# Edge stage: one radial-MLP scratch buffer per half, and tensor-product weight matmuls issued earlier in the edge loop

A Trainium2 kernel in raw Bass, reviewed for correctness before it was run.

## The reference

~~~python
import numpy as np
import jax
import jax.numpy as jnp
def _softmax(x, axis=-1):
    return jax.nn.softmax(x, axis=axis)
def _gelu(x):
    return jax.nn.gelu(x, approximate=True)
def _silu(x):
    return jax.nn.silu(x)
def _sigmoid(x):
    return jax.nn.sigmoid(x)
def _layernorm(x, axis=-1, eps=1e-05):
    m = jnp.mean(x, axis=axis, keepdims=True)
    v = jnp.var(x, axis=axis, keepdims=True)
    return (x - m) / jnp.sqrt(v + eps)
def _scatter_add(tgt, idx, src, axis=0):
    return tgt.at[idx].add(src)
def _segment_sum(src, seg, n):
    return jax.ops.segment_sum(src, seg, n)
kernel_name = 'mk_gnn_ffn_d2_gnn_r8_e14cd6'
def setup_inputs(seed: int=0):
    np.random.seed(seed)
    _w = jnp.asarray
    def _rec_inputs():
        import jax
        import jax.numpy as jnp
        _gk = jax.random.key(seed)
        x = 1.508e-05 + 1 * jax.random.normal(jax.random.fold_in(_gk, 1), (1250, 512), jnp.float32)
        src = jax.random.randint(jax.random.fold_in(_gk, 2), (40000,), 0, 1250, jnp.int32)
        dst = jax.random.randint(jax.random.fold_in(_gk, 3), (40000,), 0, 1250, jnp.int32)
        _o = jnp.argsort(dst, stable=True)
        src = src[_o]
        dst = dst[_o]
        edge_attr_4 = 0.00171547 + 0.999346 * jax.random.normal(jax.random.fold_in(_gk, 11), (40000, 4), jnp.float32)
        edge_attr_8 = 0.000126197 + 0.999763 * jax.random.normal(jax.random.fold_in(_gk, 12), (40000, 8), jnp.float32)
        return (x, src, dst, edge_attr_4, edge_attr_8)
    x, src, dst, edge_attr_4, edge_attr_8 = _rec_inputs()
    def _L0_gnn_setup():
        import jax, jax.numpy as jnp
        import numpy as np
        N_FRAMES = 16384
        D_FEAT = 512
        N_SHOTS = 256
        SHOT_LEN = N_FRAMES // N_SHOTS
        key = jax.random.key(seed)
        x = jax.random.normal(key, (N_FRAMES, D_FEAT), dtype=jnp.float32)
        starts = jnp.arange(N_SHOTS, dtype=jnp.int64) * SHOT_LEN
        ends = starts + (SHOT_LEN - 1)
        graph = jnp.stack([starts, ends], axis=1)
        return {'input': x, 'graph': graph}
    _L0_gnn_all = _L0_gnn_setup()
    _L0_gnn_in = {k: v for k, v in _L0_gnn_all.items() if k in ()}
    del _L0_gnn_all
    def _L0_ffn_setup():
        import jax, jax.numpy as jnp
        import numpy as np
        NUM_EXPERTS = 8
        TOP_K = 2
        key = jax.random.key(seed)
        ks = jax.random.split(key, 5)
        B, T, D, H, E = (8, 512, 512, 1536, NUM_EXPERTS)
        scale = 0.02
        x = jax.random.normal(ks[0], (B, T, D), dtype=jnp.float32)
        gate_w = jax.random.normal(ks[1], (E, D), dtype=jnp.float32) * scale
        w1 = jax.random.normal(ks[2], (E, H, D), dtype=jnp.float32) * scale
        w3 = jax.random.normal(ks[3], (E, H, D), dtype=jnp.float32) * scale
        w2 = jax.random.normal(ks[4], (E, D, H), dtype=jnp.float32) * scale
        return {'x': x, 'gate_w': gate_w, 'w1': w1, 'w3': w3, 'w2': w2}
    _L0_ffn_all = _L0_ffn_setup()
    _L0_ffn_in = {k: v for k, v in _L0_ffn_all.items() if k in ('gate_w', 'w1', 'w3', 'w2')}
    del _L0_ffn_all
    def _L1_gnn_setup():
        import jax, jax.numpy as jnp
        import numpy as np
        MUL = 128
        N_NODES = 1250
        N_EDGES = 20000
        R_BASIS = 8
        HIDDEN = 64
        W_NUMEL = 4 * MUL
        SQRT3 = 3.0 ** 0.5
        SILU_2MOM = 1.679177
        AVG_NUM_NEIGHBORS = 10.0
        def _lin_irreps(x0, x1, W0, W1):
            y0 = x0 @ W0 / jnp.sqrt(jnp.float32(W0.shape[0]))
            y1 = jnp.einsum('num,uv->nvm', x1, W1) / jnp.sqrt(jnp.float32(W1.shape[0]))
            return (y0, y1)
        def _forward(node_feats, edge_attrs, edge_feats, edge_index, W_up0, W_up1, W_mlp1, W_mlp2, W_mlp3, W_mlp4, W_out0, W_out1):
            num_nodes = node_feats.shape[0]
            sender, receiver = (edge_index[0], edge_index[1])
            x0 = node_feats[:, :MUL]
            x1 = node_feats[:, MUL:].reshape(num_nodes, MUL, 3)
            x0, x1 = _lin_irreps(x0, x1, W_up0, W_up1)
            h = edge_feats
            for W in (W_mlp1, W_mlp2, W_mlp3):
                h = SILU_2MOM * jax.nn.silu(h @ W / jnp.sqrt(jnp.float32(W.shape[0])))
            tpw = h @ W_mlp4 / jnp.sqrt(jnp.float32(W_mlp4.shape[0]))
            w1, w2, w3, w4 = jnp.split(tpw, 4, axis=-1)
            s0 = x0[sender]
            s1 = x1[sender]
            y0 = edge_attrs[:, 0:1]
            y1 = edge_attrs[:, 1:4]
            p1 = w1 * s0 * y0
            p2 = (w2 * s0)[:, :, None] * y1[:, None, :]
            p3 = w3[:, :, None] * s1 * y0[:, None, :]
            p4 = w4 * jnp.einsum('eum,em->eu', s1, y1) / SQRT3
            m0 = jnp.concatenate([p1, p4], axis=-1)
            m1 = jnp.concatenate([p2, p3], axis=1)
            msg0 = jax.ops.segment_sum(m0, receiver, num_segments=num_nodes)
            msg1 = jax.ops.segment_sum(m1, receiver, num_segments=num_nodes)
            o0, o1 = _lin_irreps(msg0, msg1, W_out0, W_out1)
            out = jnp.concatenate([o0, o1.reshape(num_nodes, 3 * MUL)], axis=-1)
            return out / AVG_NUM_NEIGHBORS
        key = jax.random.key(seed)
        ks = jax.random.split(key, 12)
        rn = lambda k, s: jax.random.normal(k, s, dtype=jnp.float32)
        return {'node_feats': rn(ks[0], (N_NODES, 4 * MUL)), 'edge_attrs': rn(ks[1], (N_EDGES, 4)), 'edge_feats': rn(ks[2], (N_EDGES, R_BASIS)), 'edge_index': jax.random.randint(ks[3], (2, N_EDGES), 0, N_NODES), 'W_up0': rn(ks[4], (MUL, MUL)), 'W_up1': rn(ks[5], (MUL, MUL)), 'W_mlp1': rn(ks[6], (R_BASIS, HIDDEN)), 'W_mlp2': rn(ks[7], (HIDDEN, HIDDEN)), 'W_mlp3': rn(ks[8], (HIDDEN, HIDDEN)), 'W_mlp4': rn(ks[9], (HIDDEN, W_NUMEL)), 'W_out0': rn(ks[10], (2 * MUL, MUL)), 'W_out1': rn(ks[11], (2 * MUL, MUL))}
    _L1_gnn_all = _L1_gnn_setup()
    _L1_gnn_in = {k: v for k, v in _L1_gnn_all.items() if k in ('W_up0', 'W_up1', 'W_mlp1', 'W_mlp2', 'W_mlp3', 'W_mlp4', 'W_out0', 'W_out1')}
    del _L1_gnn_all
    def _L1_ffn_setup():
        import jax, jax.numpy as jnp
        import numpy as np
        NUM_EXPERTS = 8
        TOP_K = 2
        key = jax.random.key(seed)
        k0, k1, k2, k3, k4 = jax.random.split(key, 5)
        sl, bs, hs, ffn = (256, 2, 512, 256)
        T = sl * bs
        x = jax.random.normal(k0, (sl, bs, hs), jnp.float32)
        expert_weights = jax.random.uniform(k1, (T, TOP_K), jnp.float32)
        expert_indices = jax.random.randint(k2, (T, TOP_K), 0, NUM_EXPERTS)
        w1 = jax.random.normal(k3, (NUM_EXPERTS, hs, ffn), jnp.float32) * hs ** (-0.5)
        w2 = jax.random.normal(k4, (NUM_EXPERTS, ffn, hs), jnp.float32) * ffn ** (-0.5)
        return dict(x=x, expert_weights=expert_weights, expert_indices=expert_indices, w1=w1, w2=w2)
    _L1_ffn_all = _L1_ffn_setup()
    _L1_ffn_in = {k: v for k, v in _L1_ffn_all.items() if k in ('expert_weights', 'expert_indices', 'w1', 'w2')}
    del _L1_ffn_all
    return {'x': x, 'src': src, 'dst': dst, 'edge_attr_4': edge_attr_4, 'edge_attr_8': edge_attr_8, 'L0_ffn_gate_w': _L0_ffn_in['gate_w'], 'L0_ffn_w1': _L0_ffn_in['w1'], 'L0_ffn_w3': _L0_ffn_in['w3'], 'L0_ffn_w2': _L0_ffn_in['w2'], 'L1_gnn_W_up0': _L1_gnn_in['W_up0'], 'L1_gnn_W_up1': _L1_gnn_in['W_up1'], 'L1_gnn_W_mlp1': _L1_gnn_in['W_mlp1'], 'L1_gnn_W_mlp2': _L1_gnn_in['W_mlp2'], 'L1_gnn_W_mlp3': _L1_gnn_in['W_mlp3'], 'L1_gnn_W_mlp4': _L1_gnn_in['W_mlp4'], 'L1_gnn_W_out0': _L1_gnn_in['W_out0'], 'L1_gnn_W_out1': _L1_gnn_in['W_out1'], 'L1_ffn_expert_weights': _L1_ffn_in['expert_weights'], 'L1_ffn_expert_indices': _L1_ffn_in['expert_indices'], 'L1_ffn_w1': _L1_ffn_in['w1'], 'L1_ffn_w2': _L1_ffn_in['w2']}
def reference(x, src, dst, edge_attr_4, edge_attr_8, L0_ffn_gate_w, L0_ffn_w1, L0_ffn_w3, L0_ffn_w2, L1_gnn_W_up0, L1_gnn_W_up1, L1_gnn_W_mlp1, L1_gnn_W_mlp2, L1_gnn_W_mlp3, L1_gnn_W_mlp4, L1_gnn_W_out0, L1_gnn_W_out1, L1_ffn_expert_weights, L1_ffn_expert_indices, L1_ffn_w1, L1_ffn_w2):
    import jax
    import jax.numpy as jnp
    def _L0_gnn_ref(input, graph):
        import jax, jax.numpy as jnp
        import numpy as np
        N_FRAMES = 16384
        D_FEAT = 512
        N_SHOTS = 256
        SHOT_LEN = N_FRAMES // N_SHOTS
        n = input.shape[0]
        s = graph.shape[0]
        starts = graph[:, 0]
        counts = (graph[:, 1] - graph[:, 0] + 1).astype(input.dtype)
        seg_ids = jnp.searchsorted(starts, jnp.arange(n), side='right') - 1
        sums = jax.ops.segment_sum(input, seg_ids, num_segments=s)
        means = sums / counts[:, None]
        return means[seg_ids]
    def _L0_ffn_ref(x, gate_w, w1, w3, w2):
        import jax, jax.numpy as jnp
        import numpy as np
        NUM_EXPERTS = 8
        TOP_K = 2
        B, T, D = x.shape
        E = gate_w.shape[0]
        xf = x.reshape(-1, D)
        N = xf.shape[0]
        gate_logits = xf @ gate_w.T
        weights, indices = jax.lax.top_k(gate_logits, TOP_K)
        weights = jax.nn.softmax(weights, axis=-1)
        combine = jnp.zeros((N, E), dtype=xf.dtype).at[jnp.arange(N)[:, None], indices].add(weights)
        out = jnp.zeros_like(xf)
        for e in range(E):
            h = jax.nn.silu(xf @ w1[e].T) * (xf @ w3[e].T)
            y = h @ w2[e].T
            out = out + combine[:, e:e + 1] * y
        return out.reshape(B, T, D)
    def _L1_gnn_ref(node_feats, edge_attrs, edge_feats, edge_index, W_up0, W_up1, W_mlp1, W_mlp2, W_mlp3, W_mlp4, W_out0, W_out1):
        import jax, jax.numpy as jnp
        import numpy as np
        MUL = 128
        N_NODES = 1250
        N_EDGES = 20000
        R_BASIS = 8
        HIDDEN = 64
        W_NUMEL = 4 * MUL
        SQRT3 = 3.0 ** 0.5
        SILU_2MOM = 1.679177
        AVG_NUM_NEIGHBORS = 10.0
        def _lin_irreps(x0, x1, W0, W1):
            y0 = x0 @ W0 / jnp.sqrt(jnp.float32(W0.shape[0]))
            y1 = jnp.einsum('num,uv->nvm', x1, W1) / jnp.sqrt(jnp.float32(W1.shape[0]))
            return (y0, y1)
        def _forward(node_feats, edge_attrs, edge_feats, edge_index, W_up0, W_up1, W_mlp1, W_mlp2, W_mlp3, W_mlp4, W_out0, W_out1):
            num_nodes = node_feats.shape[0]
            sender, receiver = (edge_index[0], edge_index[1])
            x0 = node_feats[:, :MUL]
            x1 = node_feats[:, MUL:].reshape(num_nodes, MUL, 3)
            x0, x1 = _lin_irreps(x0, x1, W_up0, W_up1)
            h = edge_feats
            for W in (W_mlp1, W_mlp2, W_mlp3):
                h = SILU_2MOM * jax.nn.silu(h @ W / jnp.sqrt(jnp.float32(W.shape[0])))
            tpw = h @ W_mlp4 / jnp.sqrt(jnp.float32(W_mlp4.shape[0]))
            w1, w2, w3, w4 = jnp.split(tpw, 4, axis=-1)
            s0 = x0[sender]
            s1 = x1[sender]
            y0 = edge_attrs[:, 0:1]
            y1 = edge_attrs[:, 1:4]
            p1 = w1 * s0 * y0
            p2 = (w2 * s0)[:, :, None] * y1[:, None, :]
            p3 = w3[:, :, None] * s1 * y0[:, None, :]
            p4 = w4 * jnp.einsum('eum,em->eu', s1, y1) / SQRT3
            m0 = jnp.concatenate([p1, p4], axis=-1)
            m1 = jnp.concatenate([p2, p3], axis=1)
            msg0 = jax.ops.segment_sum(m0, receiver, num_segments=num_nodes)
            msg1 = jax.ops.segment_sum(m1, receiver, num_segments=num_nodes)
            o0, o1 = _lin_irreps(msg0, msg1, W_out0, W_out1)
            out = jnp.concatenate([o0, o1.reshape(num_nodes, 3 * MUL)], axis=-1)
            return out / AVG_NUM_NEIGHBORS
        return _forward(node_feats, edge_attrs, edge_feats, edge_index, W_up0, W_up1, W_mlp1, W_mlp2, W_mlp3, W_mlp4, W_out0, W_out1)
    def _L1_ffn_ref(x, expert_weights, expert_indices, w1, w2):
        import jax, jax.numpy as jnp
        import numpy as np
        NUM_EXPERTS = 8
        TOP_K = 2
        in_shape = x.shape
        hs = in_shape[-1]
        x_flat = x.reshape(-1, hs)
        T = x_flat.shape[0]
        flat_ids = expert_indices.reshape(-1)
        order = jnp.argsort(flat_ids)
        bin_ids = flat_ids[order]
        token_ids = order // TOP_K
        xg = x_flat[token_ids]
        y = jnp.zeros_like(xg)
        for e in range(NUM_EXPERTS):
            h = jax.nn.gelu(xg @ w1[e], approximate=False)
            y = jnp.where((bin_ids == e)[:, None], h @ w2[e], y)
        w = expert_weights.reshape(-1)[order][:, None]
        out = jnp.zeros((T, hs), x.dtype).at[token_ids].add(w * y)
        return out.reshape(in_shape)
    edge_index = jnp.stack([src, dst])
    edge_index_t = jnp.stack([src, dst], axis=1)
    x = x + _L0_gnn_ref(_layernorm(x, axis=-1), edge_index_t)
    x = x + _L0_ffn_ref(_layernorm(x, axis=-1)[None], L0_ffn_gate_w, L0_ffn_w1, L0_ffn_w3, L0_ffn_w2)[0]
    x = x + _L1_gnn_ref(_layernorm(x, axis=-1), edge_attr_4, edge_attr_8, edge_index, L1_gnn_W_up0, L1_gnn_W_up1, L1_gnn_W_mlp1, L1_gnn_W_mlp2, L1_gnn_W_mlp3, L1_gnn_W_mlp4, L1_gnn_W_out0, L1_gnn_W_out1)
    x = x + _L1_ffn_ref(_layernorm(x, axis=-1)[None], L1_ffn_expert_weights, L1_ffn_expert_indices, L1_ffn_w1, L1_ffn_w2)[0]
    return x
_drawn_inputs = setup_inputs
def setup_inputs(seed=0):
    import zlib
    import numpy as np
    out = dict(_drawn_inputs(seed))
    spreads = {}
    factors = {}
    for name, (base, spread) in spreads.items():
        noise = np.random.default_rng([zlib.crc32(name.encode()), seed]).standard_normal(out[name].shape)
        drawn = base * np.exp(spread * noise) if base else spread * noise
        out[name] = jnp.asarray(drawn.astype(out[name].dtype))
    for name, factor in factors.items():
        out[name] = (out[name] * factor).astype(out[name].dtype)
    return out
~~~

## The kernel before

This version passed the check below.

Parts that the change does not touch are left out, as marked.

~~~python
from contextlib import ExitStack
import numpy as np
import concourse.bass as bass
from concourse import mybir
F32 = mybir.dt.float32
I32 = mybir.dt.int32
F32R = mybir.dt.float32r
BF16 = mybir.dt.bfloat16
ALU = mybir.AluOpType
ACT = mybir.ActivationFunctionType
AX = mybir.AxisListType
N, D = 1250, 512
NP, NT = 128, 10
NPAD = NP * NT
NE, EP, EJ = 40000, 125, 320
SEARCH_LEVELS = 16
TOP = 7
LEAVES = 2 ** (SEARCH_LEVELS - TOP)
E0, H0 = 8, 1536
TILE = 128
FT = (2 * N - E0) // TILE + E0
HB = H0 // 512
WN, NW = 64, NPAD // 64
GT = 1
GROUP = GT * TILE
NG = (NE - NW) // GROUP + NW
BT = 8
NTILE = NG * GT
NB = -(-NTILE // BT)
NREC = NB * BT
SLOTS = NREC * TILE
assert SLOTS * NREC < 2 ** 24
REC = 16
MUL, HID = 128, 64
SILU_2MOM = 1.679177
T1, E1, H1 = 512, 8, 256
BIG = float(2 ** 20)
ARENA = 42700
ZONE = HB * (4096 + 2048)
SKIP = 2 ** 20
# ... lines 41 to 52 left out
CONSTS = dict(ident=128, ones=128, before=128, node=NPAD, node_col=NT, valid=NT, right=TOP, left=TOP,
              part=1, sub512=1)
def constants():
    p = np.arange(128)[:, None]
    sub = (p >> (TOP - 1 - np.arange(TOP)[None])) & 1
    c = dict(ident=np.eye(128), ones=np.ones((128, 128)), before=p < p.T,
             node=np.broadcast_to(np.arange(NPAD), (128, NPAD)), node_col=p + NP * np.arange(NT)[None],
             valid=p + NP * np.arange(NT)[None] < N,
# ... lines 61 to 108 left out
def program(nc, consts, x, anc, sub, leaf_table, src, dst, ea4, ea8, gate, w13, w2, w_up, w_mlp1, w_mlp23,
            w_mlp4, w_out, ew, ei, v1, v2, out):
    ctx = ExitStack()
    with ctx:
        n_sem = [0]
        def sem(name):
            n_sem[0] += 1
            return ctx.enter_context(nc.semaphore(f"{name}_{n_sem[0]}"))
        def done(name):
            return Done(sem(name))
        def dram(name, shape, dt=F32):
            return nc.dram_tensor(name, shape, dt, kind="Internal").ap()
        def some(*tokens):
            return [v for v in tokens if v is not None]
        PE, V, A, G, S = (Lane(lambda s, n=n: sem(f"{n}_{s}")) for n in ("pe", "dve", "act", "pool", "sp"))
# ... lines 124 to 126 left out
        arena = ctx.enter_context(nc.sbuf_tensor("arena", [128, ARENA], F32))
        phase = [ExitStack()]
        ctx.callback(lambda: phase[0].close())
        def phase_tensor(name, words, dt=F32):
            return phase[0].enter_context(nc.sbuf_tensor(name, [128, words], dt))[:, :]
# ... lines 132 to 147 left out
        banks = [ctx.enter_context(nc.psum_tensor(f"bank{i}", [128, 512], F32)) for i in range(8)]
# ... lines 149 to 221 left out
        PAUSE = 7
# ... lines 223 to 307 left out
        def layer_norm(blocks=range(NT)):
            q = mv.rearrange("p (t c) -> p t c", c=2)
            b = slice(blocks[0], blocks[-1] + 1)
            c = V("tensor_scalar", out=eps_v[:, b], in0=q[:, b, 1], scalar1=1e-5, scalar2=None, op0=ALU.add)
            a = A("activation", c, out=nt_[:, b], in_=eps_v[:, b], func=ACT.Sqrt)
            V("reciprocal", a, out=rstd[:, b], in_=nt_[:, b])
            V("tensor_tensor", out=nt_[:, b], in0=rstd[:, b], in1=rstd[:, b], op=ALU.mult)
# ... lines 315 to 341 left out
        V("tensor_copy", out=subf, in_=sub_i.bitcast(I32))
        low, high = [find(LEAVES) for _ in range(2)], [find(LEAVES) for _ in range(2)]
        V("tensor_copy", out=low[0][:, 0:1], in_=lo_p)
        V("tensor_copy", out=high[0][:, 0:1], in_=hi_p)
        for lv in range(SEARCH_LEVELS - TOP):
            n = 2 ** lv
            a, b = lv % 2, 1 - lv % 2
            v = subf[:, n - 1:2 * n - 1]
            nl, nh = (z[b][:, 0:2 * n].rearrange("p (n s) -> p n s", s=2) for z in (low, high))
            V("tensor_copy", out=nl[:, :, 0], in_=low[a][:, 0:n])
            V("tensor_tensor", out=nl[:, :, 1], in0=low[a][:, 0:n], in1=v, op=ALU.max)
            V("tensor_tensor", out=nh[:, :, 0], in0=high[a][:, 0:n], in1=v, op=ALU.min)
            V("tensor_copy", out=nh[:, :, 1], in_=high[a][:, 0:n])
        f = (SEARCH_LEVELS - TOP) % 2
        key = find(LEAVES)
        V("tensor_tensor", out=key, in0=low[f], in1=high[f], op=ALU.is_ge)
        key_done = V("scalar_tensor_tensor", out=key, in0=key, scalar=2 * BIG, in1=low[f], op0=ALU.mult,
                     op1=ALU.add)
# ... lines 360 to 419 left out
        def turn(t):
            tr, block = turn_ln(t, normed[t])
            turned[t % 2] = A("activation", tr, out=lnT[:, :, t * NP:(t + 1) * NP], in_=block, func=ACT.Copy)
        turn(0)
        for t in range(NT):
# ... lines 425 to 483 left out
        c = V("tensor_tensor", out=first, in0=top2, in1=top1, op=ALU.subtract)
        a = A("activation", c, out=top2, in_=first, func=ACT.Exp)
        V("tensor_scalar", a, out=first, in0=top2, scalar1=1.0, scalar2=None, op0=ALU.add)
        V("reciprocal", out=wt[0], in_=first)
# ... lines 488 to 537 left out
        def load_rows(i):
            came[i] = S.dma(d_in[i % 2], rows_sent, picked, lnT_done, *some(xin_free[i % 2]), out=xin[i % 2],
                            in_=ws[i * TILE:(i + 1) * TILE])
        def split_turned(tr, free, bank, out):
            high = A("activation", tr, *some(free), out=out[:, 0], in_=bank, func=ACT.Copy)
            return V("tensor_tensor", high, out=out[:, 1], in0=bank, in1=out[:, 0].bitcast(F32), op=ALU.subtract)
        def turn_rows(i):
            s = i % 2
# ... lines 546 to 558 left out
        CHUNKS = [("up", b, k) for b in range(HB) for k in range(4)] + [("down", b, k) for b in range(HB)
                                                                         for k in (0, 2)]
        def split_weights(n):
# ... lines 562 to 567 left out
            part_high[n] = A("activation", up_in[b] if kind == "up" else dn_in[b], *some(part_free[s]),
                             out=part[s][:, 0], in_=src, func=ACT.Copy)
            part_low[n] = V("tensor_tensor", part_high[n], out=part[s][:, 1], in0=src,
                            in1=part[s][:, 0].bitcast(F32), op=ALU.subtract)
# ... lines 572 to 588 left out
        def project_up(i, b):
            q = b % 2
            pair = [banks[2 + 2 * q + c] for c in range(2)]
            for k in range(4):
                n = i * len(CHUNKS) + b * 4 + k
                split_weights(n + 2)
                st = xT[i % 2][:, :, k * 128:(k + 1) * 128]
                mm = in_parts(n, [(pair[c], st, c, k == 0, k == 3) for c in range(2)], xt[i], *some(up_free[q]))
            sl = A("activation", mm, *some(sil_free[q]), out=sil[q], in_=pair[0][:, :], func=ACT.Silu)
            xT_free[i % 2] = mm
            return lambda: make_hidden(b, q, pair, mm, sl)
        def make_hidden(b, q, pair, mm, sl):
            sil_free[q] = up_free[q] = h_made[b] = V(
                "tensor_tensor", mm, sl, *some(hid_free[b]), out=hid[:, b * 512:(b + 1) * 512], in0=pair[1][:, :],
                in1=sil[q], op=ALU.mult)
        def project_down(i, b):
            for kk in range(2):
                n = i * len(CHUNKS) + 4 * HB + 2 * b + kk
                split_weights(n + 2)
                mm = in_parts(n, [(banks[7], hT[b % 2][:, :, (2 * kk + h) * 128:(2 * kk + h + 1) * 128], h,
                                   b + kk + h == 0, b == HB - 1 and kk + h == 2) for h in range(2)],
                              h_turned[b], *some(y_read))
            hT_free[b % 2] = mm
            return mm
        e_w = [carve(2048, edge_at + 2048 * i) for i in range(2)]
        d_second = [done(f"w_second{i}") for i in range(2)]
        def load_second(e, *free):
            S.dma(d_second[e % 2], *free, out=e_w[e % 2][:, 0:1024], in_=v1[e])
            return S.dma(d_second[e % 2], *free, out=e_w[e % 2][:, 1024:2048], in_=v2[e])
        d_rec = done("records")
        assert FT * 14 >= EJ
        load_rows(0)
        load_rows(1)
        d_late = done("late_weights")
        late = zone_of(lnT_at + 3584, 1536)
        wup_sb, m23_sb, m4_sb, wo_sb = late(2 * MUL), late(256), late(512), late(512)
        for sb, w in ((wup_sb, w_up), (m23_sb, w_mlp23), (m4_sb, w_mlp4), (wo_sb, w_out)):
            ready_late = S.dma(d_late, lnT_read, out=sb, in_=w)
        turn_rows(0)
        split_weights(0)
        split_weights(1)
        for i in range(FT):
            h_made, h_turned = [None] * HB, [None] * HB
            if i > 0 and i + 1 < FT:
                load_rows(i + 1)
            project_up(i, 0)()
            project_up(i, 1)()
            turn_hidden(0)
            project_up(i, 2)()
            turn_hidden(1)
            if i + 1 < FT:
                turn_rows(i + 1)
            project_down(i, 0)
            turn_hidden(2)
            project_down(i, 1)
            mm = project_down(i, 2)
            y_read = A("activation", mm, *some(yo_free[i % 2]), out=yo[i % 2], in_=banks[7][:, :], func=ACT.Copy)
            yo_free[i % 2] = S.dma(d_out[i % 2], y_read, out=ys[i * TILE:(i + 1) * TILE], in_=yo[i % 2])
            scatter_edges(14)
        experts_read = [mm, V.last, A.last]
        scattered = (d_scatter.sem, d_scatter.count)
        next_phase()
        recs = phase_tensor("records", NREC * REC).rearrange("p (s c) -> p s c", c=REC)
        act3 = [[phase_tensor(f"hidden{r}{h}", 512, F32R) for h in range(2)] for r in range(2)]
        m4_high, m4_low = phase_tensor("w_mlp4_high", 512, F32R), phase_tensor("w_mlp4_low", 512, F32R)
        yz = zone_of(zone, ZONE)
        yg = [yz(512) for i in range(2 * NT)]
        d_yg = [done(f"pick{i}") for i in range(2 * NT)]
        yg_in = []
        for t in range(NT):
            for kk in range(2):
                i, r = 2 * t + kk, rows(t)
                yg_in.append(G.dma(d_yg[i], *yo_free, *experts_read, out=yg[i][:r], out_offset=None, in_=ys,
                                   in_offset=bass.IndirectOffsetOnAxis(ap=pair_i[kk][:r, t:t + 1], axis=0)))
        recs_in = S.dma(d_rec, scattered, *experts_read, yg_in[-1], out=recs,
                        in_=sorted_edges.rearrange("(p s) c -> p s c", p=128))
        second_in = [load_second(e, scattered) for e in range(2)]
        def combine(t):
            for kk in range(2):
                i, r = 2 * t + kk, rows(t)
                c = V("scalar_tensor_tensor", yg_in[i], weights_known, V.last, out=xs[:r, t], in0=yg[i][:r],
                      scalar=wt[kk][:r, t:t + 1], in1=xs[:r, t], op0=ALU.mult, op1=ALU.add)
            return c
        stage("node")
        normed = []
        for half in (range(0, NT // 2), range(NT // 2, NT)):
            for t in half:
                block_stats(t, combine(t))
            normed += layer_norm(half)
        table = dram("node_table", [N, 4 * MUL])
        d_tab = [done(f"table{i}") for i in range(4)]
        nz = zone_of(zone + 12000, ZONE - 12000)
        nT = [nz(512) for _ in range(2)]
        table_rows = [nz(512) for _ in range(4)]
        copied, sent, nT_free, rows_made = [None] * 2, [None] * 4, [None] * 2, [None] * 2
        def turn_node(t):
            s = t % 2
            for k in range(4):
                piece = (ln[:, t, 0:MUL] if k == 0 else
                         ln[:, t, MUL:].rearrange("p (u m) -> p m u", m=3)[:, k - 1])
                tr = PE("transpose", normed[t], *some(copied[s]), out=banks[s][:, k * 128:(k + 1) * 128], in_=piece,
                        identity=ident)
            copied[s] = A("activation", tr, *some(nT_free[s]), out=nT[s], in_=banks[s][:, :], func=ACT.Copy)
        senders = carve(NTILE, lnT_at + NB * 64).bitcast(I32)
        V("tensor_copy", recs_in, out=senders, in_=recs[:, :NTILE, 0].bitcast(I32))
        rv = recs[:, :NTILE].rearrange("p (g s) c -> p g s c", g=NG)
        rel = V("tensor_tensor", known["groups"], out=rv[:, :, :, 1], in0=rv[:, :, :, 1],
                in1=g_first.unsqueeze(2).to_broadcast([128, NG, GT]), op=ALU.subtract)
        feat = carve(NB * 64, lnT_at).rearrange("p (r k h c) -> p r k h c", r=NB, k=4, h=2)
        for h in range(2):
            packed = V("tensor_copy", out=feat[:, :, :, h],
                       in_=recs.rearrange("p (r k h) c -> p r k h c", r=NB, h=2)[:, :, :, h, 6:14])
        turn_node(0)
        for t in range(NT):
            s, r = t % 2, rows(t)
            if t + 1 < NT:
                turn_node(t + 1)
            for k in range(4):
                mm = PE("matmul", copied[s], ready_late, *some(rows_made[s]), out=banks[2 + s][:, k * 128:(k + 1) * 128],
                        lhsT=nT[s][:, k * 128:(k + 1) * 128],
                        rhs=wup_sb[:, 0:MUL] if k == 0 else wup_sb[:, MUL:2 * MUL], start=True, stop=True)
            nT_free[s] = mm
            q = t % 4
            rows_made[s] = V("tensor_scalar", mm, *some(sent[q]), out=table_rows[q], in0=banks[2 + s][:, :],
                             scalar1=MUL ** -0.5, scalar2=None, op0=ALU.mult)
            sent[q] = S.dma(d_tab[q], rows_made[s], out=table[t * NP:t * NP + r], in_=table_rows[q][:r])
        table_in = list(sent)
        node_done = [V.last, PE.last, A.last]
        stage("edge", chained=False)
        NGAT, NM, NSUM, NTP, NBANK, NHOT = 8, 6, 3, 3, 3, 4
        ring = zone_of(zone, ZONE)
        gat = [ring(512) for _ in range(NGAT)]
        d_gat = [done(f"gather{i}") for i in range(NGAT)]
        hot = [ring(2 * WN).rearrange("p (i n) -> p i n", i=2) for _ in range(NHOT)]
        picks = [ring(4 * WN).rearrange("p (c n) -> p c n", c=4) for _ in range(NM)]
        msg_a = [ring(2 * MUL) for _ in range(NM)]
        msg_b = [carve(4 * MUL, ln_at + 4 * MUL * i) for i in range(NM)]
        dot = [ring(2 * MUL) for _ in range(NM)]
        run_sum = [ring(8 * WN) for _ in range(NSUM)]
        act1, act2, fT, silu3 = ring(512), ring(512), ring(512), ring(512)
        sums = dram("sums", [NW * 128, 8 * WN])
        d_sum = [done(f"sum{i}") for i in range(NSUM)]
        sum_zero = V("memset", *node_done, ap=run_sum[NSUM - 1], constant=0.0)
        gat_free, gat_in = [None] * NGAT, {}
        def gather(i):
            s = i % NGAT
            gat_in[i] = G.dma(d_gat[s], *node_done, *table_in, *some(gat_free[s]), out=gat[s], out_offset=None,
                              in_=table, in_offset=bass.IndirectOffsetOnAxis(ap=senders[:, i:i + 1], axis=0))
        mlp_bank, mlp_n = (banks[6], banks[7]), [0]
        free = dict(bank6=None, bank7=None, fT=None, act1=None, act2=None, silu3=None)
        act3_free, mlp_out = [None] * 2, {}
        def mlp_products(r, step):
            b = mlp_bank[mlp_n[0] % 2]
            mlp_n[0] += 1
            wait = some(free[b.name])
            if step == 0:
                for k in range(4):
                    mm = PE("transpose", packed, *wait, out=b[:16, k * 128:(k + 1) * 128],
                            in_=feat[:, r, k].rearrange("p h c -> p (h c)"), identity=ident)
            elif step == 1:
                mm = free["fT"] = PE("matmul", mlp_out[0], *wait, out=b[:, :], lhsT=m1_sb[:16], rhs=fT[:16],
                                     start=True, stop=True)
            elif step == 2:
                mm = free["act1"] = PE("matmul", mlp_out[1], *wait, out=b[:, :], lhsT=m23_sb[:, 0:128], rhs=act1,
                                       start=True, stop=True)
            else:
                p = slice(64 * (step - 3), 64 * (step - 2))
                mm = free["act2"] = PE("matmul", mlp_out[2], *wait, out=b[:, :], lhsT=m23_sb[p, 128:256],
                                       rhs=act2[p], start=True, stop=True)
            return r, step, b, mm
        def mlp_function(r, step, b, mm):
            if step == 0:
                c = mlp_out[0] = A("activation", mm, *some(free["fT"]), out=fT[:16], in_=b[:16, :], func=ACT.Copy)
            elif step == 1:
                c = mlp_out[1] = A("activation", mm, *some(free["act1"]), out=act1, in_=b[:, :], func=ACT.Silu,
                                   scale=8 ** -0.5)
            elif step == 2:
                c = mlp_out[2] = A("activation", mm, *some(free["act2"]), out=act2, in_=b[:, :], func=ACT.Silu,
                                   scale=SILU_2MOM / 8)
            else:
                hl = act3[r % 2][step - 3]
                high = A("activation", mm, *some(act3_free[r % 2]), out=hl, in_=b[:, :], func=ACT.Silu,
                         scale=SILU_2MOM / 8)
                c = A("activation", *some(free["silu3"]), out=silu3[64:], in_=b[64:, :], func=ACT.Silu,
                      scale=SILU_2MOM / 8)
                free["silu3"] = mlp_out[3, r, step - 3] = V(
                    "tensor_tensor", high, c, out=hl[64:], in0=silu3[64:], in1=hl[64:].bitcast(F32),
                    op=ALU.subtract)
            free[b.name] = c
        tp_free, tp_in = [None] * NTP, {}
        tp_bank = [banks[3 + i] for i in range(NTP)]
        def weights_of(i):
            batch, k, half = i // BT, (i % BT) // 2, i % 2
            c, hl = slice(k * 128, (k + 1) * 128), act3[batch % 2][half]
            PE.quiet("matmul", mlp_out[3, batch, half], *some(tp_free[i % NTP]), out=tp_bank[i % NTP][:, :],
                     lhsT=hl[:, c], rhs=m4_high, start=True, stop=False)
            tp_in[i] = PE("matmul", out=tp_bank[i % NTP][:, :], lhsT=hl[:64, c], rhs=m4_low[:64],
                          start=False, stop=True)
            if i % BT == BT - 1:
                act3_free[batch % 2] = tp_in[i]
        hot_free, pick_free = [None] * NHOT, [None] * NM
        hot_made, pick_made, msg_made, terms_made = {}, {}, {}, {}
        def hot_of(i):
            q = (i // 2) % NHOT
            hot_made[i // 2] = V("tensor_tensor", *node_done, *some(hot_free[q]), out=hot[q],
                                 in0=K["node"][:, 0:WN].unsqueeze(1).to_broadcast([128, 2, WN]),
                                 in1=recs[:, i:i + 2, 1:2].to_broadcast([128, 2, WN]), op=ALU.is_equal)
        def picks_of(i):
            s, q = i % NM, (i // 2) % NHOT
            for c in range(4):
                pick_made[i] = A("activation", hot_made[i // 2], *some(pick_free[s]), out=picks[s][:, c],
                                 in_=hot[q][:, i % 2], func=ACT.Copy, scale=recs[:, i, 2 + c:3 + c])
        def terms_of(i):
            s, s1 = i % NM, gat[i % NGAT][:, MUL:].rearrange("p (m u) -> p m u", m=3)
            for m in (2, 0):
                terms_made[i] = A("activation", gat_in[i], *node_done, *some(msg_made.get(i - NM)),
                                  out=dot[s][:, m // 2 * MUL:(m // 2 + 1) * MUL], in_=s1[:, m], func=ACT.Copy,
                                  scale=recs[:, i, 3 + m:4 + m])
        def messages_of(i):
            s, gs = i % NM, i % NGAT
            tp = tp_bank[i % NTP][:, :].rearrange("p (w u) -> p w u", w=4)
            s1 = gat[gs][:, MUL:].rearrange("p (m u) -> p m u", m=3)
            term = [dot[s][:, 0:MUL], dot[s][:, MUL:]]
            two = V("scalar_tensor_tensor", terms_made[i], out=term[0], in0=s1[:, 1], scalar=recs[:, i, 4:5], in1=term[0],
                    op0=ALU.mult, op1=ALU.add)
            V("tensor_tensor", tp_in[i], *some(pick_free[s]), out=msg_a[s].rearrange("p (w u) -> p w u", w=2), in0=tp[:, 0:2],
              in1=gat[gs][:, 0:MUL].unsqueeze(1).to_broadcast([128, 2, MUL]), op=ALU.mult)
            three = V("tensor_tensor", two, out=term[0], in0=term[0], in1=term[1], op=ALU.add)
            gat_free[gs] = V("tensor_tensor", out=msg_b[s][:, 0:3 * MUL].rearrange("p (m u) -> p m u", m=3),
                             in0=tp[:, 2:3].to_broadcast([128, 3, MUL]), in1=s1, op=ALU.mult)
            msg_made[i] = tp_free[i % NTP] = V("tensor_tensor", three, out=msg_b[s][:, 3 * MUL:], in0=tp[:, 3],
                                               in1=term[0], op=ALU.mult)
        stored_group = {}
        bank_free, sum_free, sum_made = [None] * NBANK, [None] * NSUM, {-1: sum_zero}
        summed = {}
        def sum_up(i):
            s, g, k = i % NM, i // GT, i % GT
            bank, wait = banks[g % NBANK], [msg_made[i], pick_made[i]] + some(bank_free[g % NBANK])
            def add(cols, msg, pick, first=False, last=True):
                n = pick.shape[-1]
                return PE("matmul", *wait, out=bank[:, cols * WN:cols * WN + n], lhsT=msg, rhs=pick,
                          start=first and k == 0, stop=last and k == GT - 1, skip_group_check=True)
            y0 = picks[s][:, 0]
            add(0, msg_a[s][:, 0:MUL], y0, first=True)
            for m in range(3):
                add(1 + m, msg_b[s][:, m * MUL:(m + 1) * MUL], y0)
            add(4, msg_b[s][:, 3 * MUL:], hot[(i // 2) % NHOT][:, i % 2])
            pick_free[s] = summed[g] = add(5, msg_a[s][:, MUL:], picks[s][:, 1:4].rearrange("p c n -> p (c n)"))
            hot_free[(i // 2) % NHOT] = pick_free[s]
        def close_group(g):
            b, q = g % NBANK, g % NSUM
            sum_made[g] = bank_free[b] = V(
                "scalar_tensor_tensor", summed[g], sum_made[g - 1], *some(sum_free[q]), out=run_sum[q],
                in0=run_sum[(g - 1) % NSUM], scalar=g_same[:, g:g + 1], in1=banks[b][:, :], op0=ALU.mult,
                op1=ALU.add)
            sum_free[q] = G.dma(d_sum[q], sum_made[g], out=sums,
                                out_offset=bass.IndirectOffsetOnAxis(ap=g_row[:, g:g + 1].bitcast(I32), axis=0),
                                in_=run_sum[q], in_offset=None, bounds_check=NW * 128 - 1, oob_is_err=False)
            stored_group[g] = sum_free[q]
        m4_made = V("tensor_copy", ready_late, *node_done, out=m4_high, in_=m4_sb)
        m4_made = V("tensor_tensor", m4_made, out=m4_low, in0=m4_sb, in1=m4_high.bitcast(F32), op=ALU.subtract)
        for step in range(5):
            mlp_function(*mlp_products(0, step))
        mlp_function(*mlp_products(1, 0))
        MLP_AFTER = {6: [0], 0: [1], 2: [2], 4: [3, 4]}
        under_way = [mlp_products(1, 1)]
        PE.wait([m4_made, *node_done])
        for i in range(NGAT):
            gather(i)
        hot_of(0)
        weights_of(0)
        weights_of(1)
        for i in range(2):
            picks_of(i)
            terms_of(i)
        closed = 0
        for i in range(0, NTILE + 2, 2):
            if i + 2 < NTILE:
                hot_of(i + 2)
            for j in (i, i + 1):
                if j < NTILE:
                    messages_of(j)
                    if j + NGAT < NTILE:
                        gather(j + NGAT)
                if j - 2 >= 0:
                    sum_up(j - 2)
                if closed < (j - 2) // GT:
                    close_group(closed)
                    closed += 1
            for j in (i + 2, i + 3):
                if j < NTILE:
                    terms_of(j)
            for j in (i + 2, i + 3):
                if j < NTILE:
                    picks_of(j)
            for step in under_way:
                mlp_function(*step)
            for j in (i + 2, i + 3):
                if j < NTILE:
                    weights_of(j)
            batch = (i + 4) // BT + 1
            under_way = [mlp_products(batch, step) for step in MLP_AFTER[(i + 2) % BT] if batch < NB]
        close_group(NG - 1)
        edges_made = V.last
        stage("out")
        p4 = A("activation", ready_late, out=wo_sb[:, MUL:2 * MUL], in_=wo_sb[:, MUL:2 * MUL], func=ACT.Copy,
               scale=3 ** -0.5)
        sums_in = [ring(8 * WN) for i in range(6)]
        d_sin = [done(f"sums_in{i}") for i in range(6)]
        sin_free, o_free = [None] * 6, [None] * 2
        def load_sums(w):
            g = NG - NW + w
            return S.dma(d_sin[w % 6], *node_done, *(stored_group[g - k] for k in range(NSUM)),
                         *some(sin_free[w % 6]), out=sums_in[w % 6], in_=sums[w * 128:(w + 1) * 128])
        inn = {w: load_sums(w) for w in range(6)}
        next_phase()
        x_hl = phase_tensor("nodes_hl", 2 * 4 * T1, F32R).rearrange("p (s k n) -> p s k n", s=2, k=4)
        a1_hl = phase_tensor("w_in_hl", 2048, F32R).rearrange("p (s k h) -> p s k h", s=2, k=4)
        a2_hl = phase_tensor("w_out_hl", 2048, F32R).rearrange("p (s k d) -> p s k d", s=2, k=2)
        h_hl = [phase_tensor(f"second_hidden_hl{i}", 1024, F32R).rearrange("p (s n) -> p s n", s=2)
                for i in range(2)]
        a1_free, a2_free, a1_made, a2_made = None, None, {}, {}
        def in_two(src, out, *after):
            high = A("activation", *after, out=out[0], in_=src, func=ACT.Copy)
            return V("tensor_tensor", high, out=out[1], in0=src, in1=out[0].bitcast(F32), op=ALU.subtract)
        def split_in(e):
            w = e_w[e % 2]
            a1_made[e] = in_two(w[:, 0:1024], [a1_hl[:, q].rearrange("p k h -> p (k h)") for q in range(2)],
                                second_in[e], *some(a1_free))
        def split_out(e):
            w = e_w[e % 2]
            a2_made[e] = in_two(w[:, 1024:2048], [a2_hl[:, q].rearrange("p k d -> p (k d)") for q in range(2)],
                                second_in[e], *some(a2_free))
            if e + 2 < E1:
                second_in.append(load_second(e + 2, a2_made[e]))
        A.wait([summed[NG - 1], edges_made])
        V.wait([summed[NG - 1]])
        split_in(0)
        split_out(0)
        out_scale = (SILU_2MOM / 8) / 16 / 10
        for t in range(NT):
            s = t % 2
            bank = banks[4 + s]
            for h in range(2):
                w = 2 * t + h
                q = w % 6
                for k in range(4):
                    for n, blk in enumerate((0, 4) if k == 0 else (4 + k, k)):
                        o = (256 if k else 0) + n * MUL
                        mm = PE("matmul", inn[w], p4, *some(o_free[s]),
                                out=bank[64 * h:64 * h + WN, k * 128:(k + 1) * 128],
                                lhsT=sums_in[q][:, blk * WN:(blk + 1) * WN], rhs=wo_sb[:, o:o + MUL],
                                start=n == 0, stop=n == 1)
                sin_free[q] = mm
                if w + 6 < NW:
                    inn[w + 6] = load_sums(w + 6)
            r = rows(t)
            V("scalar_tensor_tensor", mm, out=xs[:r, t, 0:MUL], in0=bank[:r, 0:MUL], scalar=out_scale,
              in1=xs[:r, t, 0:MUL], op0=ALU.mult, op1=ALU.add)
            xv = xs[:r, t, MUL:].rearrange("p (u m) -> p m u", m=3)
            o_free[s] = V("scalar_tensor_tensor", out=xv, in0=bank[:r, MUL:].rearrange("p (m u) -> p m u", m=3),
                          scalar=out_scale, in1=xv, op0=ALU.mult, op1=ALU.add)
            if t < T5:
                block_stats(t, o_free[s])
        stage("second")
        d_store = done("store")
        S.dma(d_store, o_free[1], out=out[T5 * NP:NP * (NT - 1)].rearrange("(t p) d -> p t d", p=NP),
              in_=xs[:, T5:NT - 1])
        S.dma(d_store, o_free[1], out=out[NP * (NT - 1):], in_=xs[:last, NT - 1])
        normed = layer_norm(range(T5))
        sz = zone_of(zone, ZONE)
        hidT = [sz(512) for i in range(2)]
        turned = [None, None]
        for t in range(T5):
            tr, block = turn_ln(t, normed[t])
            turned[t % 2] = lnT_done = in_two(block, [x_hl[:, q, :, t * NP:(t + 1) * NP] for q in range(2)], tr)
        V("tensor_copy", ready_ew, out=ei_sb, in_=ei_sb.bitcast(I32))
        co = sz(E1 * T5).rearrange("p (e t) -> p e t", e=E1)
        cw = sz(2 * T5).rearrange("p (t k) -> p t k", k=2)
        for e in range(E1):
            V("scalar_tensor_tensor", out=cw, in0=ei_sb.rearrange("p (t k) -> p t k", k=2), scalar=float(e),
              in1=ew_sb.rearrange("p (t k) -> p t k", k=2), op0=ALU.is_equal, op1=ALU.mult)
            coef = V("tensor_reduce", out=co[:, e], in_=cw, op=ALU.add, axis=AX.X)
        h_free, yb_free, hb_free, h_made = [None] * 2, [None] * 4, [None] * 2, [None] * 2
        PASSES = ((0, 0), (0, 1), (1, 0))
        n_y = 0
        for e in range(E1):
            for h in range(2):
                bank = banks[2 + h]
                for k in range(4):
                    for a, b in PASSES:
                        mm = PE("matmul", lnT_done, a1_made[e], *some(hb_free[h]), out=bank[:, :],
                                lhsT=a1_hl[:, a, k, h * 128:(h + 1) * 128], rhs=x_hl[:, b, k],
                                start=k + a + b == 0, stop=k == 3 and a == 1)
                gelu = hb_free[h] = A("activation", mm, *some(h_made[h]), out=hidT[h], in_=bank[:, :], func=ACT.Gelu)
                h_made[h] = in_two(hidT[h], [h_hl[h][:, q] for q in range(2)], gelu, *some(h_free[h]))
            a1_free = mm
            if e + 1 < E1:
                split_in(e + 1)
            for t in range(T5):
                q = n_y % 4
                bank = banks[4 + q]
                for k in range(2):
                    for a, b in PASSES:
                        mm = PE("matmul", h_made[k], a2_made[e], *some(yb_free[q]), out=bank[:, :],
                                lhsT=h_hl[k][:, a, t * NP:(t + 1) * NP], rhs=a2_hl[:, b, k],
                                start=k + a + b == 0, stop=k == 1 and a == 1)
                yb_free[q] = V("scalar_tensor_tensor", mm, coef, out=xs[:, t], in0=bank[:, :],
                               scalar=co[:, e, t:t + 1], in1=xs[:, t], op0=ALU.mult, op1=ALU.add)
                n_y += 1
            h_free, a2_free = [mm, mm], mm
            if e + 1 < E1:
                split_out(e + 1)
        stored = S.dma(d_store, V.last, out=out[0:T5 * NP].rearrange("(t p) d -> p t d", p=NP), in_=xs[:, 0:T5])
        S.wait([stored, (d_pair.sem, d_pair.count), *sum_free, *sent, *yo_free, filled, zeroed, scattered])
        block = ctx.enter_context(nc.Block())
        for lane, where in ((PE, block.tensor), (V, block.vector), (A, block.scalar), (G, block.gpsimd),
                            (S, block.sync)):
            where(lane.run)
def kernel(**inputs):
    import concourse.bacc as bacc
    from concourse.bass_utils import run_bass_kernel_spmd
    a = {k: np.asarray(v) for k, v in inputs.items()}
    above, below, leaf = search_tree()
    src, dst = a["src"], a["dst"]
    leaf32 = leaf.astype(np.int32)
    table = np.stack([leaf32, np.where(leaf32 < 0, np.int32(NE - 1), leaf32), src[leaf], dst[leaf]], 1)
    def feature_rows(w, k):
        return w.reshape(w.shape[0], k, 128, w.shape[-1]).transpose(0, 2, 1, 3)
    w1, w3, w2 = (a[f"L0_ffn_{n}"].transpose(0, 2, 1) for n in ("w1", "w3", "w2"))
    w13 = np.stack([feature_rows(w, 4).reshape(E0, 128, 4, HB, 512) for w in (w1, w3)], 4)
    w13 = w13.transpose(3, 0, 1, 2, 4, 5).reshape(HB * E0 * 128, 4096)
    w2 = w2.reshape(E0, HB, 4, 128, D).transpose(1, 0, 3, 2, 4).reshape(HB * E0 * 128, 2048)
    def twice(w):
        z = np.zeros_like(w)
        return np.block([[w, z], [z, w]])
    g = {k[7:]: v for k, v in a.items() if k.startswith("L1_gnn_")}
    arrays = dict(
# ... lines 1027 to 1030 left out
        w_mlp23=np.concatenate([twice(g["W_mlp2"]), np.tile(g["W_mlp3"], (2, 2))], 1),
# ... lines 1032 to 1038 left out
    for name, v in arrays.items():
        v = np.ascontiguousarray(v)
        given[f"in_{name}"] = v
        args.append(nc.dram_tensor(f"in_{name}", v.shape, mybir.dt.from_np(v.dtype), kind="ExternalInput").ap())
    out = nc.dram_tensor("out", (N, D), F32, kind="ExternalOutput").ap()
# ... lines 1044 to 1046 left out
~~~

## The change

The edge loop makes the per-edge tensor-product weights with a small MLP whose last SiLU layer runs in two halves, steps 3 and 4. The change gives each half its own full-precision SiLU buffer, so that the ScalarE write of step 4 no longer waits for the VectorE subtraction of step 3. It also issues `weights_of(i + 2)` at the top of each trip, because its PSUM bank was released by `messages_of(i - 1)` one trip earlier. PE can then work while VectorE forms the messages, and `weights_of(i + 3)` stays late because its bank is the one `messages_of(i)` reads.

~~~diff
--- before.py
+++ after.py
@@ -724,9 +724,9 @@
         msg_a = [ring(2 * MUL) for _ in range(NM)]
         msg_b = [carve(4 * MUL, ln_at + 4 * MUL * i) for i in range(NM)]
         dot = [ring(2 * MUL) for _ in range(NM)]
         run_sum = [ring(8 * WN) for _ in range(NSUM)]
-        act1, act2, fT, silu3 = ring(512), ring(512), ring(512), ring(512)
+        act1, act2, fT, silu3 = ring(512), ring(512), ring(512), [ring(512) for _ in range(2)]
         sums = dram("sums", [NW * 128, 8 * WN])
         d_sum = [done(f"sum{i}") for i in range(NSUM)]
         sum_zero = V("memset", *node_done, ap=run_sum[NSUM - 1], constant=0.0)
         gat_free, gat_in = [None] * NGAT, {}
@@ -734,9 +734,10 @@
             s = i % NGAT
             gat_in[i] = G.dma(d_gat[s], *node_done, *table_in, *some(gat_free[s]), out=gat[s], out_offset=None,
                               in_=table, in_offset=bass.IndirectOffsetOnAxis(ap=senders[:, i:i + 1], axis=0))
         mlp_bank, mlp_n = (banks[6], banks[7]), [0]
-        free = dict(bank6=None, bank7=None, fT=None, act1=None, act2=None, silu3=None)
+        free = dict(bank6=None, bank7=None, fT=None, act1=None, act2=None)
+        free |= {3: None, 4: None}
         act3_free, mlp_out = [None] * 2, {}
         def mlp_products(r, step):
             b = mlp_bank[mlp_n[0] % 2]
             mlp_n[0] += 1
@@ -768,12 +769,13 @@
             else:
                 hl = act3[r % 2][step - 3]
                 high = A("activation", mm, *some(act3_free[r % 2]), out=hl, in_=b[:, :], func=ACT.Silu,
                          scale=SILU_2MOM / 8)
-                c = A("activation", *some(free["silu3"]), out=silu3[64:], in_=b[64:, :], func=ACT.Silu,
+                full = silu3[step - 3]
+                c = A("activation", *some(free[step]), out=full[64:], in_=b[64:, :], func=ACT.Silu,
                       scale=SILU_2MOM / 8)
-                free["silu3"] = mlp_out[3, r, step - 3] = V(
-                    "tensor_tensor", high, c, out=hl[64:], in0=silu3[64:], in1=hl[64:].bitcast(F32),
+                free[step] = mlp_out[3, r, step - 3] = V(
+                    "tensor_tensor", high, c, out=hl[64:], in0=full[64:], in1=hl[64:].bitcast(F32),
                     op=ALU.subtract)
             free[b.name] = c
         tp_free, tp_in = [None] * NTP, {}
         tp_bank = [banks[3 + i] for i in range(NTP)]
@@ -864,8 +866,9 @@
         closed = 0
         for i in range(0, NTILE + 2, 2):
             if i + 2 < NTILE:
                 hot_of(i + 2)
+                weights_of(i + 2)
             for j in (i, i + 1):
                 if j < NTILE:
                     messages_of(j)
                     if j + NGAT < NTILE:
@@ -882,11 +885,10 @@
                 if j < NTILE:
                     picks_of(j)
             for step in under_way:
                 mlp_function(*step)
-            for j in (i + 2, i + 3):
-                if j < NTILE:
-                    weights_of(j)
+            if i + 3 < NTILE:
+                weights_of(i + 3)
             batch = (i + 4) // BT + 1
             under_way = [mlp_products(batch, step) for step in MLP_AFTER[(i + 2) % BT] if batch < NB]
         close_group(NG - 1)
         edges_made = V.last
~~~

## The check

The check is the build for the chip, then a run in the instruction-level simulator with its race detector on. The run must end, and the outputs must be finite and agree with the reference within bounds. The ways it can end:

A. it passes
B. a data race: two accesses to the same memory (SBUF, PSUM or DRAM) that nothing orders, a PSUM bank conflict among them
C. a semaphore race: a wait that different increments can meet, or an increment or clear that is not ordered with a wait and can change what the wait sees
D. deadlock or hang: instructions wait on each other for ever, whether the build finds the cycle, the simulator stops, or the run times out
E. NaN or inf turns up in an output or on the way
F. wrong values: finite, but they differ from the reference by more than the check allows
G. a read of memory that was never written or still holds another tile's data, or an access out of bounds
H. the build refuses the kernel: no space, an operand or instruction that the hardware rules do not allow, or a check of the builder such as low-precision accumulation
I. the chip stops the program with an error

## The review, before the run

The riskiest part is the arena layout, because `silu3` grows inside a ring that overlays node-stage buffers.

**Ring offsets, in words from `zone`, assuming `zone_of` hands out space upward.**
- `gat` 0–4096, `hot` to 4608, `picks` to 6144, `msg_a` to 7680, `dot` to 9216, `run_sum` to 10752.
- `act1` to 11264, `act2` to 11776, `fT` to 12288.
- `silu3` was 12288–12800. Now `silu3[0]` is 12288–12800 and `silu3[1]` is 12800–13312.
- `sums_in` then ends at 16384, below ZONE = 18432, so space suffices.

**Node-stage overlay.** `nz = zone_of(zone + 12000, ZONE - 12000)` puts `nT` at 12000–13024 and `table_rows[0]` at 13024–13536.
- The old `silu3` touched only `nT`. PE reads `nT`, and the ScalarE write follows a later PE product through `mm`, so that overlap was ordered.
- `silu3[1]` also covers words 13024–13312 of `table_rows[0]`. The `sent[q] = S.dma(...)` copies read that buffer to fill the DRAM table.

**Who orders the new overlap?**
- The last reader of `table_rows[0]` is the DMA for t = 8. VectorE's wait on `sent[0]` at t = 8 covers only the t = 4 transfer, and no t = 12 exists to wait for the t = 8 one.
- `node_done = [V.last, PE.last, A.last]` holds no DMA token. `table_in` is waited for only by `gather`, on the Pool lane.
- The first write of `silu3[1]` is `mlp_function(*mlp_products(0, 4))`, before any `gather`. Its `c` waits on `free[4]`, which is None. The preceding `high` waits on `mm`, whose chain is PE, earlier activations, VectorE's `packed` and `rows_made` (up to t = 7), and the late-weight loads. None of these observes the t = 8 store.
- ScalarE first learns of `table_in` through `gat_in` in `terms_of`, which comes later in its program.
- So ScalarE writes partitions 64–127 of words 13024–13312 with nothing ordering it after a DMA read of the same bytes. Several MLP steps lie between, so values may well come out right, but a race detector that follows ordering should object.
- A `stage()` that barriers every lane and DMA would close this. The explicit `*node_done` and `*table_in` waits after `stage("edge", chained=False)` suggest it does not.

**Checked and found safe.**
- Tensor-product banks: `weights_of(i + 2)` uses bank (i + 2) % 3, last read by `messages_of(i - 1)` in the previous trip, so `tp_free` already holds that token. `weights_of(i + 3)` reuses the bank of i and still follows `messages_of(i)`.
- MLP results: batch 1 steps 3 and 4 are issued at the end of trip 2 and evaluated in trip 4. `weights_of(8)` is at the top of trip 6, so its `mlp_out` key exists. This repeats every 8 edge tiles.
- `act3` reuse: `weights_of(7)` sets `act3_free[0]` in trip 4, and batch 2 overwrites `act3[0]` in trip 12.
- Deadlock: every new wait names a token created earlier in the trace. PE's wait for `msg_made[i - 1]` at the top of a trip needs only products already issued on PE.
- `silu3` recycling: `free[3]` and `free[4]` hold the VectorE subtraction that read each buffer, and each `c` waits for its own.
- MLP banks: `free[b.name] = c` is still the last ScalarE read of the bank.
- `sums_in` moved by 512 words. Its loads wait on `stored_group`, issued by Pool after gathers that waited on `table_in`, so its overlap with `table_rows` is ordered.
- Numerics and dtypes are unchanged: the same operations run on the same shapes.

The place that deserves the least trust is `silu3[1]` against `table_rows[0]` before the first gather.

A 14%, B 78%, C 1%, D 2%, E 1%, F 2%, G 1%, H 1%, I 0%.

Forecast: B.

## The result

The version failed with a data race.

~~~text
RaceCondition: Single-core race (core 0)
WRITE(arena) without proper synchronization with prior op READ(arena) that updates table0_66 to 48, but this WRITE only waited on table0_66 >= 16. The prior op is SDMA packets on HWDGE queue of SP (qSPDynamicHW) engines 0,1,2,3,4,5,6,7,8,9,10,11,12,13,14,15 (#78 on engine 0).
Prior Instruction I-25589 :  SP DMACopy wait:S[dve_node_63]>=75 out=[dt.float32@node_table_set+524288:[[512, 128], [1, 512]]] in=[dt.float32@arena_set+35204:[[42700, 128], [1, 512]]] queue=qSPDynamicHW mode=Copy oob_is_err=True cce_op=AluOpType.bypass single_packet=False ant_dge_precooked=True  update:S[table0_66]+=16
Current Instruction I-17541 : ACT Activation out=[dt.float32@arena_set+2767780:[[42700, 64], [1, 512]]] in=[dt.float32@bank6_set+32768:[[512, 64], [1, 512]], 0, 0.209897125, 0] func=ActivationFunctionType.Silu  update:S[act_edge_72]++1
~~~

## The repair

A later version passed the same check. Against the failing version:

~~~diff
--- before.py
+++ after.py
@@ -671,19 +671,19 @@
             return c
         stage("node")
         normed = []
         for half in (range(0, NT // 2), range(NT // 2, NT)):
             for t in half:
                 block_stats(t, combine(t))
             normed += layer_norm(half)
         table = dram("node_table", [N, 4 * MUL])
         d_tab = [done(f"table{i}") for i in range(4)]
-        nz = zone_of(zone + 12000, ZONE - 12000)
+        nz = zone_of(zone + ZONE - 3072, 3072)
         nT = [nz(512) for _ in range(2)]
         table_rows = [nz(512) for _ in range(4)]
         copied, sent, nT_free, rows_made = [None] * 2, [None] * 4, [None] * 2, [None] * 2
         def turn_node(t):
             s = t % 2
             for k in range(4):
                 piece = (ln[:, t, 0:MUL] if k == 0 else
                          ln[:, t, MUL:].rearrange("p (u m) -> p m u", m=3)[:, k - 1])
                 tr = PE("transpose", normed[t], *some(copied[s]), out=banks[s][:, k * 128:(k + 1) * 128], in_=piece,
~~~

## Why

**Addresses.** The tool's two patterns give the overlap directly. The reader is `in=[dt.float32@arena_set+35204:[[42700, 128], [1, 512]]]`, which is words 35204 to 35716 of all 128 partitions. The writer starts at `arena_set+2767780`. Subtracting 64 × 42700 = 2732800 leaves word 34980, so it covers words 34980 to 35492 of partitions 64 to 127. The two share 288 words, 35204 to 35492.

**Which buffers.** Counting ring offsets from `zone`, the change puts `silu3[0]` at 12288–12800 and `silu3[1]` at 12800–13312. The node stage's `nz = zone_of(zone + 12000, ZONE - 12000)` puts `nT` at 12000–13024 and `table_rows[0]` at 13024–13536. The difference 13024 − 12800 = 224 equals 35204 − 34980, so the writer is `silu3[1]` and the reader is `table_rows[0]`. Before the change the ring's MLP scratch ended at 12800, which was 224 words short of `table_rows[0]`. One more 512-word buffer ran 288 words past that.

**Which operations.** The DMA's destination offset is 524288 = 8 × 128 × 512 elements, so it is the store of t = 8 from `sent[q] = S.dma(d_tab[q], ...)` with q = 0. The stores of t = 0, 4 and 8 raise `table0_66` to 16, 32 and 48. The writer is `c = A("activation", *some(free[step]), out=full[64:], ...)` of batch 0, step 4. The first five calls of `mlp_products` take banks 6, 7, 6, 7, 6, which fits the printed `bank6_set`.

**Why nothing orders them.**
- `free[4]` is still None there, so `c` has no wait of its own. The `high` before it waits on a PE product.
- During the node loop PE learns of VectorE through `*some(rows_made[s])`. At t = 9 that is the scaling of t = 7.
- By t = 7 VectorE had waited for `sent[0]` once, at t = 4, for the store of t = 0.
- VectorE's wait at t = 8, for the value 32, is never passed on along this path. No later node trip exists to wait for 48.

This agrees with "this WRITE only waited on table0_66 >= 16". `node_done` holds only the last VectorE, PE and ScalarE operations, and `*table_in` is waited for by `gather`, which comes later in the code.

**The repair.** Its one changed line is `nz = zone_of(zone + ZONE - 3072, 3072)`. ZONE is 3 × 6144 = 18432, so `nT` moves to 15360–16384 and `table_rows` to 16384–18432. The edge-stage scratch ends at 13312 and `sums_in` at 16384, so `table_rows` meets no ring buffer at all. `sums_in[4]` and `sums_in[5]` now cover `nT`, but `load_sums` waits on `*node_done`, which includes PE's last read. The picked rows `yg` end at 10240 and stay clear.

This is a cure and does not merely silence the check. No wait was added; the two operations no longer touch the same bytes. The 3072 words are exactly six buffers of 512.

The repaired version keeps both the split `silu3` and the earlier `weights_of(i + 2)`. The move of `weights_of` therefore has nothing to do with the failure. The split is at fault only through the address it took.

**Not settled.** The bodies of `stage` and `Lane` are left out, so the path to 16 is inferred from the calls; the message shows that no ordering came from elsewhere. The run does not show whether any value would have been wrong. Adding `*table_in` to the waits of the first step 4 activation should also order the pair (not run).

## On a chip

The hazard is real on a chip: the Trainium skill's page "Trainium Architecture — The Big Picture" calls unsynchronised access to the same memory a real hazard, and "DMA: Bandwidth & Descriptors" says that only the full semaphore increment shows a transfer's data has landed. By the code's addresses, a late store could put SiLU values into node-table rows 1088 to 1151, columns 0 to 287, which later gathers read. Whether the store would ever be that late is not shown, since several MLP steps lie between.

## The review in hindsight

The review named the fault and its letter. The deciding step was laying both zones over each other in words: "`silu3[1]` also covers words 13024–13312 of `table_rows[0]`." It then asked who waits for the last store, and found that `node_done` holds no DMA token and that only `gather` waits for `table_in`. The tool's addresses give the same 288 words and the same t = 8 transfer.

One step was right but could be carried further. "VectorE's wait on `sent[0]` at t = 8 covers only the t = 4 transfer" is true of VectorE, but ScalarE inherits less. PE's last `rows_made` token is that of t = 7, so of the stores from `table_rows[0]` ScalarE knows only that of t = 0. Hence the message says 16 and not 32, and the store of t = 4 was not covered along this path either. The forecast does not change.

The doubt about `stage("edge", chained=False)` was fair, since its body is left out.

## What to carry to other kernels

When a buffer is added to a hand-placed ring, every later buffer moves, so recompute the offsets and lay them over those of the previous phase in the same memory. For each new overlap, find every earlier reader and writer of those bytes, outgoing DMAs included, and the exact token that the new writer inherits from each. A wait that frees a ring slot covers the previous use of that slot, so such waits leave the last transfers of a loop uncovered. A list of last engine operations does not cover the DMAs still reading their results.
